# A change to a kernel

A Trainium2 kernel in raw Bass for eight cores. Each change is traced through the code before it is run; then its result is given, and at the end why.

## The inputs

The reference program's inputs, by name, type and shape, before any split over the cores:

~~~text
x: float32 [32, 64, 256]
ctx_2048: float32 [32, 64, 256]
L0_xattn_gamma: float32 [64]
L0_xattn_beta: float32 [64]
L0_xattn_Wq: float32 [512, 64]
L0_xattn_bq: float32 [512]
L0_xattn_Wkv: float32 [1024, 64]
L0_xattn_bkv: float32 [1024]
L0_xattn_Wo: float32 [64, 512]
L0_xattn_bo: float32 [64]
L1_xattn_ln1_w: float32 [256]
L1_xattn_ln1_b: float32 [256]
L1_xattn_ln2_w: float32 [256]
L1_xattn_ln2_b: float32 [256]
L1_xattn_maa_x: float32 [256]
L1_xattn_maa_w: float32 [256]
L1_xattn_maa_k: float32 [256]
L1_xattn_maa_v: float32 [256]
L1_xattn_maa_r: float32 [256]
L1_xattn_maa_g: float32 [256]
L1_xattn_maa_w1: float32 [256, 160]
L1_xattn_maa_w2: float32 [5, 32, 256]
L1_xattn_time_decay: float32 [256]
L1_xattn_decay_w1: float32 [256, 64]
L1_xattn_decay_w2: float32 [64, 256]
L1_xattn_faaaa: float32 [32, 8, 1]
L1_xattn_Wr: float32 [256, 256]
L1_xattn_Wk: float32 [256, 256]
L1_xattn_Wv: float32 [256, 256]
L1_xattn_Wg: float32 [256, 256]
L1_xattn_Wo: float32 [256, 256]
L1_xattn_gn_w: float32 [256]
L1_xattn_gn_b: float32 [256]
L1_xattn_fmaa_k: float32 [256]
L1_xattn_fmaa_r: float32 [256]
L1_xattn_fWk: float32 [256, 256]
L1_xattn_fWr: float32 [256, 256]
L1_xattn_fWv: float32 [256, 256]
~~~

## The kernel

This version passes the check below. Parts that the changes do not touch are left out, as marked.

~~~python
import numpy as np
import concourse.bass as bass
from concourse import mybir
from concourse.alu_op_type import AluOpType as ALU
from contextlib import ExitStack
from typing import Callable, NamedTuple
FP32 = mybir.dt.float32
FR = mybir.dt.float32r
BF16 = mybir.dt.bfloat16
ACT = mybir.ActivationFunctionType
CORES = 8
B_ALL, L, C = 32, 64, 256
B = B_ALL // CORES
P = 128
PAIRS = B // 2
CC = 64
HP = 4
H = 2 * HP
QT = C // P
UNITS = B * HP
T = B * L
TT = T // P
CT = C // P
HS = 8
MAA = 5
MD = 32
DD = 64
EPS = 1e-5
VECTORS = ["ln1_w", "ln1_b", "ln2_w", "ln2_b", "maa_x", "maa_w", "maa_k", "maa_v", "maa_r", "maa_g",
           "time_decay", "faaaa", "gn_w", "gn_b", "fmaa_k", "fmaa_r"]
SQUARES = ["Wr", "Wk", "Wv", "Wg", "Wo", "fWk", "fWr", "fWv"]
FIELDS0 = [("block", P), ("gamma", 1), ("beta", 1), ("wq", HP * CC), ("wk", HP * CC), ("bq", 2 * HP),
           ("wv", HP * CC), ("wo", HP * CC), ("bv", HP), ("bo", 1), ("ident", P)]
FIELDS = [*[(n, CT) for n in VECTORS],
# ... lines 35 to 37 left out
def offsets(fields):
    at, out = 0, {}
    for name, width in fields:
        out[name] = (at, width)
        at += width
    return out, at
OFF, WIDTH = offsets(FIELDS)
OFF0, WIDTH0 = offsets(FIELDS0)
PARTS0 = [0, OFF0["wq"][0], OFF0["wv"][0], WIDTH0]
def build(nc, dram):
    with ExitStack() as es:
        def sb(name, shape, dtype=FP32):
            return es.enter_context(nc.sbuf_tensor(name, shape, dtype))
        def sem(name):
            return es.enter_context(nc.semaphore(name))
        shared = Shared(nc, es, sb, sem)
# ... lines 54 to 57 left out
            def _(sp):
                for layer in (first, second):
                    layer.sync(sp)
            @program.gpsimd
            def _(pool):
                for layer in (first, second):
                    layer.gpsimd(pool)
            @program.vector
            def _(dve):
                for layer in (first, second):
                    layer.vector(dve)
            @program.scalar
            def _(act):
                for layer in (first, second):
                    layer.scalar(act)
            @program.tensor
            def _(pe):
                for layer in (first, second):
                    layer.tensor(pe)
# ... lines 77 to 82 left out
class Shared:
    def __init__(self, nc, es, sb, sem):
        self.psum = es.enter_context(nc.psum_tensor("psum", [P, 8 * 512], FP32))
        self.banks = [self.psum[:, b * 512:(b + 1) * 512] for b in range(8)]
# ... lines 87 to 102 left out
        self.low_product = sem("low_product")
    def par(self, name, *dims):
        at, width = OFF[name]
        v = self.params[:, at:at + width]
        return v.rearrange("p (a b) -> p a b", a=dims[0]) if dims else v
    def keep_clock(self, nc, bank, n):
        for _ in range(n):
            nc.tensor.matmul(bank[:, :], self.idle[:, 0:P], self.idle[:, :], start=True, stop=True)
class Norm:
# ... lines 112 to 123 left out
        self.turned = sem("turned_" + name)
# ... lines 125 to 127 left out
    def moments(self, nc, dve, X, j):
        nc.vector.bn_stats(self.stat[:, j, :], X[:, j, :]).then_inc(self.stats_done, 1)
        dve.wait_ge(self.stats_done, j + 1)
        nc.vector.bn_aggr(self.mom[:, j, :], self.stat[:, j, :]).then_inc(self.moments_done, 1)
    def inverse_std(self, nc, act, eps, j):
        act.wait_ge(self.moments_done, j + 1)
        nc.scalar.activation(self.rstd[:, j:j + 1], self.mom[:, j, 1:2], ACT.Ln, bias=eps[:, 0:1])\
            .then_inc(self.log_done, 1)
        act.wait_ge(self.log_done, j + 1)
        nc.scalar.activation(self.rstd[:, j:j + 1], self.rstd[:, j:j + 1], ACT.Exp, scale=-0.5)\
            .then_inc(self.rstd_done, 1)
    def normalise(self, nc, dve, X, j):
        dve.wait_ge(self.rstd_done, j + 1)
        nc.vector.tensor_scalar(self.xh[:, j, :], X[:, j, :], self.mom[:, j, 0:1], self.rstd[:, j:j + 1],
                                ALU.subtract, ALU.mult).then_inc(self.normalised, 1)
    def turn(self, nc, pe, banks, ident, tokens):
        for j in tokens:
            pe.wait_ge(self.normalised, j + 1)
            for c in range(CT):
                ins = nc.tensor.transpose(banks[c][:, j * P:(j + 1) * P], self.xh[:, j, c * P:(c + 1) * P],
                                          ident[:, :])
                if j == tokens[-1]:
                    ins.then_inc(self.turned, 1)
    def tokens_before(self, c, tokens):
        return by_sample(self.sx[:, c, :])[:, tokens, :], self.xa[:, c, tokens, 0:L], self.xa[:, c, tokens, 1:L + 1]
    def affine(self, nc, act, banks, weight, bias, samples, done=0):
        for c in range(CT):
            act.wait_ge(self.turned, done + c + 1)
            nc.scalar.activation(self.xa[:, c, samples, 1:L + 1], by_sample(banks[c][:, 0:T])[:, samples, :],
                                 ACT.Identity, scale=weight[:, c:c + 1], bias=bias[:, c:c + 1])\
                .then_inc(self.affine_done, 1)
    def diff(self, nc, dve, c, samples, done=0):
        dve.wait_ge(self.affine_done, done + (c + 1 if done else CT))
        dve.wait_ge(self.state_in, 1)
        difference, before, token = self.tokens_before(c, samples)
        nc.vector.tensor_tensor(difference, before, token, ALU.subtract).then_inc(self.diff_done, 1)
def by_sample(t):
    return t.rearrange("p (b l) -> p b l", l=L)
PAIR_SAMPLES = [slice(0, 2), slice(2, 4)]
def low_inputs(nc, dve, shared, pair):
    N1 = shared.norm1
    samples, done = PAIR_SAMPLES[pair], CT * pair
    for c in range(CT):
        N1.diff(nc, dve, c, samples, done)
    for c in range(CT):
        dve.wait_ge(N1.diff_done, done + c + 1)
        difference, _, token = N1.tokens_before(c, samples)
        nc.vector.scalar_tensor_tensor(by_sample(shared.xx[:, c, :])[:, samples, :], difference,
                                       shared.par("maa_x")[:, c:c + 1], token, ALU.mult, ALU.add)\
            .then_inc(shared.low_input, 1)
def low_products(nc, pe, shared, pair, low_banks):
    maa_w1 = shared.par("maa_w1", CT)
    for bank, cols in zip(low_banks, (slice(0, P), slice(P, P + MD))):
        for ci in range(CT):
            pe.wait_ge(shared.low_input, CT * pair + ci + 1)
            ins = nc.tensor.matmul(bank, maa_w1[:, ci, cols], shared.xx[:, ci, pair * P:(pair + 1) * P],
                                   start=ci == 0, stop=ci == CT - 1)
        ins.then_inc(shared.low_product, 1)
def attention(nc, sb, sem, shared, dram):
    banks, X, ident, norm1 = shared.banks, shared.X, shared.ident, shared.norm1
    p0 = sb("params0_sb", [P, WIDTH0])
    def par0(name, *dims):
        at, width = OFF0[name]
        t = p0[:, at:at + width]
        return t.rearrange("p (a b) -> p a b", a=dims[0]) if dims else t
    wq, wk, wv, wo = (par0(n, HP, CC) for n in ("wq", "wk", "wv", "wo"))
    bq, bv, block = par0("bq", HP, 2), par0("bv"), par0("block")
    SCALE = CC ** -0.5
    HALF = [slice(0, CC), slice(CC, P)]
    HALF_PAIRS = [(h, copy) for h in range(2) for copy in range(2)]
    stats = sb("stats", [P, PAIRS, 6])
    moments = sb("moments", [P, PAIRS, 2])
    offset = sb("offset", [P, PAIRS])
    spread = sb("spread_sq", [P, PAIRS])
    rstd = sb("gn_rstd_sb", [P, PAIRS])
    gn_scale = sb("gn_scale", [P, PAIRS])
    shift_neg = sb("shift_neg", [P, PAIRS])
    gn_shift = sb("gn_shift", [P, PAIRS])
    out_bias = sb("out_bias", [P, 1])
    wqk = sb("wqk", [P, HP, 2, CC])
    qq_bias = sb("qq_bias", [P, HP])
    wz = sb("wz", [P, HP, 2, CC])
# ... lines 210 to 213 left out
    PROBS = 2
    probs = sb("probs", [P, PROBS, 2, QT, C])
    neg_max = sb("neg_max", [P, 2, 4])
    sums = sb("sums", [P, 2, 4])
    recip = sb("recip", [P, 2, 4])
    pT = sb("pT", [P, 2, 2, QT, C])
    turned = banks[4:6]
    acc = [banks[6 + s][:, 0:C] for s in range(2)]
    spare = banks[7]
    block_mean, block_var = spare[:, 0:PAIRS], spare[:, PAIRS:2 * PAIRS]
    qk_fold = [b[:, 0:HP * CC].rearrange("p (v c) -> p v c", v=HP) for b in banks[0:2]]
    bias_fold = banks[6][:, 0:2 * HP].rearrange("p (v h) -> p v h", h=2)
    z_fold = [b[:, 0:HP * CC].rearrange("p (v c) -> p v c", v=HP) for b in (spare, banks[6])]
    bias_out = banks[6][:, C:C + 1]
    def scores(g, h):
        return banks[2 * (g % 2) + h]
    def both_scores(g):
        first = shared.psum[:, 4 * (g % 2) * C:4 * (g % 2 + 1) * C]
        return first.rearrange("p (a n) -> p a n", n=C)
    def by_head(bank):
        return bank[:, :].rearrange("p (h c) -> p h c", h=H)
    def blocks(bank):
        return bank[:, :].rearrange("p (b q) -> p b q", q=CC)
    def row_half(g, r):
        return pT[:, g % 2, :, :, :].rearrange("p h k (a r q) -> p (h k a) r q", a=QT, r=2)[:, :, r, :]
    loaded_x = sem("loaded_x")
    loaded0 = [sem(f"loaded0_part{part}") for part in range(3)]
    loaded_cd = [sem("loaded_cd0"), sem("loaded_cd1")]
    loaded_params = sem("loaded_params")
# ... lines 243 to 257 left out
    wqk_by_act = sem("wqk_by_act")
    wqk_by_dve = sem("wqk_by_dve")
    qq_bias_ready = sem("qq_bias_ready")
    wz_by_act = sem("wz_by_act")
    wz_by_dve = sem("wz_by_dve")
    out_bias_ready = sem("out_bias_ready")
    xn_ready = sem("xn_ready")
    scores_ready = sem("scores_ready")
    max_ready = sem("max_ready")
    probs_ready = sem("probs_ready")
    recip_ready = sem("recip_ready")
    norm_ready = sem("norm_ready")
    turned_ready = sem("turned_ready")
    pT_by_act = sem("pT_by_act")
    pT_by_dve = sem("pT_by_dve")
    qq_full = sem("qq_full")
    qq_by_act = sem("qq_by_act")
    qq_by_dve = sem("qq_by_dve")
    z_full = sem("z_full")
    z_by_act = sem("z_by_act")
    z_by_dve = sem("z_by_dve")
    attended = sem("attended")
    first_added = sem("first_added")
    residual_added = sem("residual_added")
    IN_SLOT = {1: ("z", 1), 3: ("qq", 4), 5: ("qq", 5), 6: ("qq", 6), 7: ("qq", 7), 8: ("z", 2), 10: ("z", 3),
               13: ("ln", 0)}
    def product_banks(kind, n):
        if kind == "qq" and n in (1, 3):
            return (banks[2], banks[3]) if n == 1 else (spare, banks[6])
        return turned
    def sync(sp):
        sp.dma_start(X[:, :, :], dram["x_dram"].rearrange("(a s) l n -> (s l) a n", s=2)).then_inc(loaded_x, 16)
        for half in range(2):
            sp.dma_start(cd[HALF[half], :, :], dram["ctx_dram"].rearrange("b l n -> l b n"))\
                .then_inc(loaded_cd[half], 16)
        last = slice(*PARTS0[2:4])
        sp.dma_start(p0[:, last], dram["params0_dram"][:, last]).then_inc(loaded0[2], 16)
        for loaded in (loaded0[1], *loaded_cd, loaded0[2]):
            sp.wait_ge(loaded, 16)
        sp.dma_start(shared.shift[:, :, :, :], dram["shift_dram"]).then_inc(loaded_shift, 16)
        sp.dma_start(shared.state[:, :, :, :], dram["state_dram"]).then_inc(loaded_state, 16)
        sp.dma_start(shared.params[:, :], dram["params_dram"]).then_inc(loaded_params, 16)
    def gpsimd(pool):
        pool.wait_ge(loaded0[2], 16)
        nc.gpsimd.tensor_copy(ident[:, :], par0("ident")).then_inc(ident_copied, 1)
        def normalise(g, h):
            s = g % 2
            pool.wait_ge(recip_ready, 2 * g + h + 1)
            for q in range(QT):
                n = 2 * h + q
                row = probs[:, g % PROBS, h, q, :]
                nc.gpsimd.tensor_scalar(row, row, recip[:, s, n:n + 1], 1.0, ALU.mult, ALU.mult)\
                    .then_inc(norm_ready, 1)
        for g in range(UNITS):
            for h in range(2):
                normalise(g, h)
            if g == UNITS // 2 + 1:
                pool.wait_ge(loaded_shift, 16)
                nc.gpsimd.tensor_copy(norm1.xa[:, :, :, 0], shared.shift[:, 1, :, :]).then_inc(norm1.state_in, 1)
                nc.gpsimd.tensor_copy(shared.norm2.xa[:, :, :, 0], shared.shift[:, 0, :, :])\
                    .then_inc(shared.norm2.state_in, 1)
                pool.wait_ge(loaded_state, 16)
                nc.gpsimd.tensor_copy(shared.a[:, :, :, 0], shared.state.rearrange("p c t b -> p (c t) b"))\
                    .then_inc(shared.constants_ready, 1)
                nc.gpsimd.memset(shared.wd[:, :, :, 0:1], 0.0).then_inc(shared.constants_ready, 1)
                pool.wait_ge(loaded_params, 16)
                at = OFF["gn_w"][0]
                nc.gpsimd.tensor_scalar(shared.gn_half.rearrange("p a c -> p (a c)"),
# ... lines 326 to 333 left out
    def vector(dve):
# ... lines 335 to 346 left out
        dve.wait_ge(gn_offsets, 1)
        nc.vector.tensor_tensor(spread[:, :], offset[:, :], offset[:, :], ALU.mult).then_inc(gn_offsets, 1)
        dve.wait_ge(gn_offsets, 2)
        nc.vector.tensor_tensor(spread[:, :], spread[:, :], var, ALU.add).then_inc(gn_offsets, 1)
        dve.wait_ge(qk_folded, 1)
        nc.vector.tensor_scalar(wqk[:, :, 1, :], qk_fold[1], SCALE, None, ALU.mult).then_inc(wqk_by_dve, 1)
        dve.wait_ge(gn_rstd, 1)
        nc.vector.tensor_scalar(gn_scale[:, :], rstd[:, :], par0("gamma"), None, ALU.mult).then_inc(gn_affine, 1)
        dve.wait_ge(gn_affine, 1)
        nc.vector.tensor_tensor(shift_neg[:, :], gn_scale[:, :], block_mean, ALU.mult).then_inc(gn_affine, 1)
        dve.wait_ge(gn_affine, 2)
        nc.vector.tensor_scalar(gn_shift[:, :], shift_neg[:, :], -1.0, par0("beta"), ALU.mult, ALU.add)\
            .then_inc(gn_affine, 1)
        dve.wait_ge(gn_affine, 3)
        for p in range(PAIRS):
            nc.vector.tensor_scalar(xn[:, p, :], X[:, p, :], gn_scale[:, p:p + 1], gn_shift[:, p:p + 1],
                                    ALU.mult, ALU.add).then_inc(xn_ready, 1)
        dve.wait_ge(bias_folded, 1)
        for h in range(2):
# ... lines 366 to 368 left out
        def row_max(g):
            dve.wait_ge(scores_ready, g + 1)
            nc.vector.tensor_reduce(neg_max[:, g % 2, :], both_scores(g), mybir.AxisListType.X, ALU.max, negate=True)\
                .then_inc(max_ready, 1)
        def invert_sums(g, h):
            s, cols = g % 2, slice(2 * h, 2 * h + 2)
            dve.wait_ge(probs_ready, 4 * g + 2 * h + 2)
            nc.vector.reciprocal(recip[:, s, cols], sums[:, s, cols]).then_inc(recip_ready, 1)
        def take(kind, n):
            bank = product_banks(kind, n)
            if kind == "qq":
                p, v = divmod(n, HP)
                dve.wait_ge(qq_full, n + 1)
                nc.vector.tensor_scalar(qq[:, 2 * p + 1, v, :], bank[1][:, 0:C], qq_bias[:, v:v + 1], None, ALU.add)\
                    .then_inc(qq_by_dve, 1)
            elif kind == "ln":
                dve.wait_ge(norm1.turned, CT)
                nc.vector.tensor_scalar(norm1.xa[:, 1, PAIR_SAMPLES[0], 1:L + 1], by_sample(bank[1][:, 0:P]),
                                        shared.par("ln1_w")[:, 1:2], shared.par("ln1_b")[:, 1:2], ALU.mult, ALU.add)\
                    .then_inc(norm1.affine_done, 1)
            else:
                dve.wait_ge(z_full, n + 1)
                nc.vector.tensor_copy(z[:, n, 1, :, :], by_head(bank[1])).then_inc(z_by_dve, 1)
        def take_pT(g):
            dve.wait_ge(turned_ready, g + 1)
            if g > 1:
                dve.wait_ge(attended, g - 1)
            nc.vector.tensor_copy(row_half(g, 1), blocks(turned[1])).then_inc(pT_by_dve, 1)
        def add_residual(m, part):
            i, s = divmod(m, 2)
            rows = HALF[s]
            if part == 0:
                dve.wait_ge(attended, HP * (m + 1))
                nc.vector.scalar_tensor_tensor(X[rows, i, :], acc[s][0:CC], out_bias[rows, 0:1], X[rows, i, :],
                                               ALU.add, ALU.add).then_inc(first_added, 1)
            else:
                dve.wait_ge(first_added, m + 1)
                nc.vector.tensor_tensor(X[rows, i, :], acc[s][CC:P], X[rows, i, :], ALU.add)\
                    .then_inc(residual_added, 1)
        take("qq", 0)
# ... lines 409 to 411 left out
        dve.wait_ge(z_folded, 1)
        nc.vector.tensor_copy(wz[:, :, 1, :], z_fold[1]).then_inc(wz_by_dve, 1)
        nc.vector.tensor_tensor(out_bias[:, :], par0("bo"), bias_out, ALU.add).then_inc(out_bias_ready, 1)
        invert_sums(0, 0)
        row_max(1)
        invert_sums(0, 1)
        dve.wait_ge(out_bias_ready, 1)
        take("z", 0)
        invert_sums(1, 0)
        take("qq", 3)
        for g in range(UNITS):
            m, v = divmod(g, HP)
            if g > 0:
                take_pT(g - 1)
            if g in IN_SLOT:
                take(*IN_SLOT[g])
            if g + 2 < UNITS:
                row_max(g + 2)
            if g + 1 < UNITS:
                for h in range(2) if g > 0 else (1,):
                    invert_sums(g + 1, h)
            if m > 0 and v in (1, 2):
                add_residual(m - 1, v - 1)
            if m == B - 2 and v == 3:
                dve.wait_ge(residual_added, 2)
                norm1.moments(nc, dve, X, 0)
            if m == B - 1 and v == 0:
                norm1.normalise(nc, dve, X, 0)
        take_pT(UNITS - 1)
        low_inputs(nc, dve, shared, 0)
        for part in range(2):
            add_residual(B - 1, part)
        dve.wait_ge(residual_added, B)
        norm1.moments(nc, dve, X, 1)
        norm1.normalise(nc, dve, X, 1)
    def scalar(act):
        for part in range(2):
            cols = slice(*PARTS0[part:part + 2])
            act.dma_start(p0[:, cols], dram["params0_dram"][:, cols]).then_inc(loaded0[part], 16)
        act.preload_act_table_set("natural_log_exp_and_others")
        act.wait_ge(eps_set, 1)
        act.wait_ge(gn_vars, 1)
# ... lines 454 to 459 left out
        def exps(g, h):
            s = g % 2
            act.wait_ge(max_ready, g + 1)
            if g >= PROBS:
                act.wait_ge(turned_ready, g - PROBS + 1)
            for q in range(QT):
                n = 2 * h + q
                nc.scalar.activation(probs[:, g % PROBS, h, q, :], scores(g, h)[:, q * C:(q + 1) * C], ACT.Exp,
                                     bias=neg_max[:, s, n:n + 1], accum_out=sums[:, s, n:n + 1])\
                    .then_inc(probs_ready, 1)
        def take(kind, n):
            bank = product_banks(kind, n)
            if kind == "qq":
                p, v = divmod(n, HP)
                act.wait_ge(qq_full, n + 1)
                nc.scalar.activation(qq[:, 2 * p, v, :], bank[0][:, 0:C], ACT.Identity, bias=qq_bias[:, v:v + 1])\
                    .then_inc(qq_by_act, 1)
            elif kind == "ln":
                act.wait_ge(norm1.turned, CT)
                nc.scalar.activation(norm1.xa[:, 0, PAIR_SAMPLES[0], 1:L + 1], by_sample(bank[0][:, 0:P]),
                                     ACT.Identity, scale=shared.par("ln1_w")[:, 0:1],
                                     bias=shared.par("ln1_b")[:, 0:1]).then_inc(norm1.affine_done, 1)
            else:
                act.wait_ge(z_full, n + 1)
                nc.scalar.copy(z[:, n, 0, :, :], by_head(bank[0])).then_inc(z_by_act, 1)
        def take_pT(g):
            act.wait_ge(turned_ready, g + 1)
            if g > 1:
                act.wait_ge(attended, g - 1)
            nc.scalar.copy(row_half(g, 0), blocks(turned[0])).then_inc(pT_by_act, 1)
        take("qq", 0)
        take("qq", 1)
        exps(0, 0)
        take("qq", 2)
        exps(0, 1)
        act.wait_ge(z_folded, 1)
        nc.scalar.copy(wz[:, :, 0, :], z_fold[0]).then_inc(wz_by_act, 1)
        exps(1, 0)
        take("z", 0)
        exps(1, 1)
        take("qq", 3)
        for g in range(UNITS):
# ... lines 502 to 514 left out
    def tensor(pe):
# ... lines 516 to 534 left out
        def wait_taken(kind, n):
            if kind == "ln":
                pe.wait_ge(norm1.affine_done, CT)
            else:
                pe.wait_ge(qq_by_act if kind == "qq" else z_by_act, n + 1)
                pe.wait_ge(qq_by_dve if kind == "qq" else z_by_dve, n + 1)
        def product(kind, n):
            bank = product_banks(kind, n)
            if kind == "qq":
                p, v = divmod(n, HP)
                pe.wait_ge(xn_ready, p + 1)
                if n == 0:
                    pe.wait_ge(wqk_by_act, 1)
                    pe.wait_ge(wqk_by_dve, 1)
                for s in range(2):
                    ins = nc.tensor.matmul(bank[s][:, 0:C], wqk[HALF[s], v, :, :], xn[HALF[s], p, :],
                                           start=True, stop=True)
                ins.then_inc(qq_full, 1)
            elif kind == "ln":
                norm1.turn(nc, pe, bank, ident, [0])
            else:
                if n == 0:
                    for loaded in loaded_cd:
                        pe.wait_ge(loaded, 16)
                for k in range(QT):
                    ins = nc.tensor.matmul(bank[k][:, :], cd[HALF[k], n, k * P:(k + 1) * P], wz[HALF[k], :, :, :],
                                           start=True, stop=True)
                ins.then_inc(z_full, 1)
        def score(g):
# ... lines 564 to 572 left out
            if g > 1:
                pe.wait_ge(probs_ready, 4 * (g - 1))
            for q in range(QT):
                for h in range(2):
                    ins = nc.tensor.matmul(scores(g, h)[:, q * C:(q + 1) * C],
                                           qq[HALF[h], m, v, q * P:(q + 1) * P], cd[HALF[h], m, :],
                                           start=True, stop=True)
            ins.then_inc(scores_ready, 1)
        def turn(g):
            if g == 0:
                pe.wait_ge(ident_copied, 1)
                wait_taken("z", 0)
            else:
                pe.wait_ge(pT_by_act, g)
                pe.wait_ge(pT_by_dve, g)
            if g in IN_SLOT:
                wait_taken(*IN_SLOT[g])
            for h in range(2):
                pe.wait_ge(norm_ready, 4 * g + 2 * h + 2)
                for k in range(QT):
                    for q in range(QT):
                        for r, rows in enumerate(HALF):
                            ins = nc.tensor.transpose(blocks(turned[r])[:, (h * QT + k) * QT + q, :],
                                                      probs[rows, g % PROBS, h, q, k * P:(k + 1) * P],
                                                      ident[rows, rows])
            ins.then_inc(turned_ready, 1)
        def attend(g):
            m, v = divmod(g, HP)
            if g == 0:
                pe.wait_ge(qq_by_dve, HP)
            if v == 0:
                pe.wait_ge(z_by_act, m + 1)
                pe.wait_ge(z_by_dve, m + 1)
                if m > 1:
                    pe.wait_ge(residual_added, m - 1)
            pe.wait_ge(pT_by_act, g + 1)
            pe.wait_ge(pT_by_dve, g + 1)
            for k in range(QT):
                for h in range(2):
                    ins = nc.tensor.matmul(acc[m % 2][HALF[h]], z[:, m, k, 2 * v + h, :], pT[:, g % 2, h, k, :],
                                           start=v == 0 and k == 0, stop=v == HP - 1 and k == QT - 1,
                                           skip_group_check=True)
            ins.then_inc(attended, 1)
# ... lines 616 to 631 left out
        score(1)
        pe.wait_ge(probs_ready, 4)
        shared.keep_clock(nc, banks[1], 3)
        pe.wait_ge(wz_by_act, 1)
        pe.wait_ge(wz_by_dve, 1)
        wait_taken("qq", 2)
        product("z", 0)
        pe.wait_ge(out_bias_ready, 1)
        product("qq", 3)
        for g in range(UNITS):
            m, v = divmod(g, HP)
            if g + 2 < UNITS:
                score(g + 2)
            if g in IN_SLOT:
                pe.wait_ge(pT_by_act, g)
                pe.wait_ge(pT_by_dve, g)
                product(*IN_SLOT[g])
            if g > 0:
                attend(g - 1)
            turn(g)
            if g == 0:
                pe.wait_ge(probs_ready, 8)
                shared.keep_clock(nc, banks[2], 3)
        attend(UNITS - 1)
        low_products(nc, pe, shared, 0, low_banks_of(shared, 0))
        shared.keep_clock(nc, banks[0], 7)
    return Layer(sync, gpsimd, vector, scalar, tensor)
def low_banks_of(shared, pair):
    if pair == 0:
        return shared.banks[6][:, 0:P], shared.banks[6][0:MD, P:2 * P]
    return shared.banks[4][:, 0:P], shared.banks[5][0:MD, 0:P]
def rwkv(nc, sb, sem, shared, dram):
    par, banks, X, ident = shared.par, shared.banks, shared.X, shared.ident
    N1, N2, wd, a = shared.norm1, shared.norm2, shared.wd, shared.a
    ones8, mean8, centre8 = par("ones8"), par("mean8"), par("centre8")
    gather = par("gather", HS)
    maa_w1, maa_w2, maa_w2g = par("maa_w1", CT), par("maa_w2", 4), par("maa_w2g")
    decay_w1, decay_w2 = par("decay_w1", CT), par("decay_w2")
    W = {n: par(n, CT) for n in SQUARES}
    vec = {n: par(n) for n in VECTORS}
    low1 = sb("low1", [P, T])
    low2 = sb("low2", [MD, T])
# ... lines 674 to 679 left out
    RING = 6
    LAG = 3
    VRING = 2
# ... lines 683 to 697 left out
    S = {n: sem("l1_" + n) for n in names}
    decay_low = banks[6][0:DD, 0:T]
    bank = [bank[:, 0:T] for bank in banks]
# ... lines 701 to 703 left out
    MIX_BEFORE = {2: 0, 3: 1, 4: 3}
    HALVES = [slice(0, P), slice(P, T)]
    def mix_count(i, c=CT - 1, half=1):
        return CT * i + c + 1 + (2 * CT if half else 0)
    k_bank, v_bank, decay_bank, r_bank = [bank[7], bank[7]], [bank[4], bank[5]], [bank[5], bank[6]], [bank[6], bank[7]]
# ... lines 709 to 714 left out
    VALUES = [(0, slice(0, C), bank[2]), (1, slice(0, P), bank[3][:, 0:P]), (1, slice(P, C), bank[4][:, 0:P])]
    MIX = ("w", "k", "v", "r", "g")
    SRC = {"w": 0, "k": 1, "v": 2, "r": 3, "g": 4}
    MIXED_BY_POOL = ("k", "r")
    STEPS = [(c, t) for c in range(CT) for t in range(HS)]
    NS = len(STEPS)
    RS_BY_DVE = (NS - 1,)
    KV_BY_POOL = (3, 6, 9, 12)
    SPREADS = [0, 1, 3, 2, 4, 6, 5, 7, 9, 8, 10, 12, 11, 13, 14, 15]
    def spread_bank(n):
        return v_banks[SPREADS.index(n) % VRING]
    def kv_before(n):
        return sum(1 for m in range(n + 1) if m not in KV_BY_POOL)
    def wait_spread_taken(engine, n):
        if n in KV_BY_POOL:
            engine.wait_ge(S["spread_copied"], KV_BY_POOL.index(n) + 1)
        else:
            engine.wait_ge(S["kv_by_dve"], kv_before(n))
    def count(step, group):
        return sum(1 for n in range(step + 1) if (n in RS_BY_DVE) == group)
    def wait_rs(engine, n):
        by_dve = n in RS_BY_DVE
        engine.wait_ge(S["rs_by_dve" if by_dve else "rs_by_pool"], count(n, by_dve))
    def wait_mixed(engine, name):
        by_pool = name in MIXED_BY_POOL
        own = [m for m in MIX if (m in MIXED_BY_POOL) == by_pool]
        engine.wait_ge(S["mixed_by_pool" if by_pool else "mixed_by_dve"], own.index(name) + 1)
    def tiles_by_sample(t):
        return t.rearrange("p c (b l) -> p c b l", b=B)
    def sync(sp):
        for b in range(TT):
            sp.wait_ge(S["output_ready"], sum(1 for piece in VALUES if piece[0] <= b))
            sp.dma_start(dram["out_dram"][b], X[:, b, :]).then_inc(S["stored"], 16)
        sp.wait_ge(S["stored"], 16 * TT)
    def gpsimd(pool):
# ... lines 750 to 753 left out
        def products_with_k(n):
            c = STEPS[n][0]
            at = KV_BY_POOL.index(n)
            pool.wait_ge(S["spread_copied"], at + 1)
            pool.wait_ge(S["k_taken"], c + 1)
            nc.gpsimd.tensor_tensor(a[:, n, :, 1:L], by_sample(spread_copy[:, at % 2, :])[:, :, 0:L - 1],
                                    by_sample(k[:, c, :])[:, :, 0:L - 1], ALU.mult).then_inc(S["kv_by_pool"], 1)
        for n, (c, t) in enumerate(STEPS):
            if n + 2 in KV_BY_POOL:
# ... lines 763 to 772 left out
    def vector(dve):
        def mixed(dst, N, weight, c, done, samples):
            nc.vector.scalar_tensor_tensor(by_sample(dst[:, c, :])[:, samples, :],
                                           by_sample(N.sx[:, c, :])[:, samples, :],
                                           vec[weight][:, c:c + 1], N.xa[:, c, samples, 1:L + 1],
                                           ALU.mult, ALU.add).then_inc(done, 1)
        dve.wait_ge(shared.constants_ready, 3 + HS)
        for c in range(CT):
            dve.wait_ge(N1.turned, CT + c + 1)
            nc.vector.tensor_scalar(N1.xa[:, c, PAIR_SAMPLES[1], 1:L + 1], by_sample(turn1[c][:, P:T]),
                                    vec["ln1_w"][:, c:c + 1], vec["ln1_b"][:, c:c + 1], ALU.mult, ALU.add)\
                .then_inc(N1.affine_done, 1)
        low_inputs(nc, dve, shared, 1)
        def add_token(name):
            dve.wait_ge(S["mix_difference"], mix_count(MIX.index(name)))
            x = tiles_by_sample(xj[SRC[name]][:, :, :])
            nc.vector.tensor_tensor(x, x, N1.xa[:, :, :, 1:L + 1], ALU.add).then_inc(S["mixed_by_dve"], 1)
        def mix_difference(i, c, half=None):
            name = MIX[i]
            tokens = slice(0, T) if half is None else HALVES[half]
            dve.wait_ge(S["mix_product"], mix_count(i, c, 0 if half == 0 else 1))
            nc.vector.scalar_tensor_tensor(xj[SRC[name]][:, c, tokens], mix_banks[i][c][:, tokens],
                                           vec["maa_" + name][:, c:c + 1], N1.sx[:, c, tokens],
                                           ALU.add, ALU.mult).then_inc(S["mix_difference"], 1)
        def mix_in(i, half=None):
            for c in range(CT):
                mix_difference(i, c, half)
            if MIX[i] not in MIXED_BY_POOL and half != 0:
                add_token(MIX[i])
# ... lines 802 to 807 left out
        def v_low(c):
            dve.wait_ge(S["v_high"], c + 1)
            nc.vector.tensor_tensor(vlo[:, c, :], v_bank[c], vhi[:, c, :].bitcast(FP32), ALU.subtract)\
                .then_inc(S["v_low"], 1)
        def ruk(c):
            dve.wait_ge(S["r_taken"], c + 1)
            nc.vector.scalar_tensor_tensor(uk[:, c, :], k[:, c, :], vec["faaaa"][:, c:c + 1], r[:, c, :],
                                           ALU.mult, ALU.mult).then_inc(S["ruk_ready"], 1)
        def own_part(c):
            dve.wait_ge(S["ruk_summed"], c + 1)
            dve.wait_ge(S["v_taken"], c + 1)
            nc.vector.tensor_tensor(own[:, c, :], ruk_bank[c], v1[:, c, :], ALU.mult).then_inc(S["own_ready"], 1)
        def gate(c):
            dve.wait_ge(S["gate_tanh"], c + 1)
            nc.vector.scalar_tensor_tensor(g[:, c, :], g[:, c, :], 1.0, gate_bank[c], ALU.add, ALU.mult)\
                .then_inc(S["gate_ready"], 1)
        def place_decay(c):
            dve.wait_ge(S["decay_ready"], c + 1)
            dve.wait_ge(S["v_taken"], 1)
            nc.vector.tensor_copy(decay_in_psum[c], wd[:, c, :, :]).then_inc(S["decay_placed"], 1)
        def products_with_r(n):
            c = STEPS[n][0]
            dve.wait_ge(S["state_ready"], n + 1)
            if n >= RING:
                dve.wait_ge(S["rs_summed"], n - RING + 1)
            nc.vector.tensor_tensor(rs[:, n % RING, :], r[:, c, :], s[:, n % RING, :], ALU.mult)\
                .then_inc(S["rs_by_dve"], 1)
# ... lines 835 to 855 left out
        def group_norm(c, part):
            if part == 0:
                dve.wait_ge(S["group_rstd"], c + 1)
                nc.vector.scalar_tensor_tensor(yd[:, c, :], y[c], shared.gn_half[:, 0, c:c + 1],
                                               rstd[:, c, :], ALU.mult, ALU.mult).then_inc(S["scaled"], 1)
            if part == 1:
                dve.wait_ge(S["scaled"], c + 1)
                dve.wait_ge(S["gate_ready"], c + 1)
                nc.vector.scalar_tensor_tensor(yd[:, c, :], yd[:, c, :], shared.gn_half[:, 1, c:c + 1],
                                               g[:, c, :], ALU.add, ALU.mult).then_inc(S["gated"], 1)
        v_low(0)
        BETWEEN = {0: [lambda: place_decay(0)], 1: [lambda: mix_difference(MAA - 1, 0)], 2: [lambda: mix_difference(MAA - 1, 1)],
# ... lines 868 to 880 left out
        def residual(b):
            dve.wait_ge(S["output_product"], b + 1)
            nc.vector.tensor_tensor(X[:, b, :], output_bank[b], X[:, b, :], ALU.add)\
                .then_inc(S["residual_added"], 1)
# ... lines 885 to 890 left out
        N2.moments(nc, dve, X, 1)
        dve.wait_ge(N2.turned, 2)
        nc.vector.tensor_scalar(N2.xa[:, 1, PAIR_SAMPLES[0], 1:L + 1], by_sample(turn2[0][1][:, 0:P]),
                                vec["ln2_w"][:, 1:2], vec["ln2_b"][:, 1:2], ALU.mult, ALU.add)\
            .then_inc(S["affine_by_dve"], 1)
        def difference(b):
            dve.wait_ge(N2.affine_done, 1 if b == 0 else 1 + CT)
            if b == 0:
                dve.wait_ge(S["affine_by_dve"], 1)
                dve.wait_ge(N2.state_in, 1)
            samples = PAIR_SAMPLES[b]
            nc.vector.tensor_tensor(tiles_by_sample(N2.sx[:, :, :])[:, :, samples, :],
                                    N2.xa[:, :, samples, 0:L], N2.xa[:, :, samples, 1:L + 1],
                                    ALU.subtract).then_inc(N2.diff_done, 1)
        def mixes_of(b):
            dve.wait_ge(N2.diff_done, b + 1)
            for dst, weight, done in ((fk, "fmaa_k", S["key_input"]), (fr, "fmaa_r", S["receptance_input"])):
                for c in range(CT):
                    mixed(dst, N2, weight, c, done, PAIR_SAMPLES[b])
# ... lines 910 to 914 left out
        for b in range(TT):
            dve.wait_ge(S["key_relu"], b + 1)
            nc.vector.tensor_tensor(kk[:, b, :], kk[:, b, :], kk[:, b, :], ALU.mult).then_inc(S["key_squared"], 1)
        def gate_value(n):
            b, cols, bank_cols = VALUES[n]
            dve.wait_ge(S["value_product"], n + 1)
            dve.wait_ge(S["receptance_tanh"], b + 1)
            nc.vector.scalar_tensor_tensor(rr[:, b, cols], rr[:, b, cols], 1.0, bank_cols, ALU.add, ALU.mult)\
                .then_inc(S["value_gated"], 1)
        def add_value(n):
            b, cols, _ = VALUES[n]
            dve.wait_ge(S["value_gated"], n + 1)
            nc.vector.scalar_tensor_tensor(X[:, b, cols], rr[:, b, cols], 0.5, X[:, b, cols], ALU.mult, ALU.add)\
                .then_inc(S["output_ready"], 1)
        gate_value(0)
        add_value(0)
        for part in (gate_value, add_value):
            for n in range(1, len(VALUES)):
                part(n)
    def scalar(act):
        act.preload_act_table(ACT.Tanh)
        for pair in range(PAIRS):
            for n, (low, bank) in enumerate(zip((low1, low2), low_banks_of(shared, pair))):
                act.wait_ge(shared.low_product, 2 if pair == 0 else 2 + n + 1)
                nc.scalar.activation(low[:, pair * P:(pair + 1) * P], bank, ACT.Tanh).then_inc(S["low_tanh"], 1)
        act.wait_ge(S["decay_low"], 1)
        nc.scalar.activation(dh[:, :], decay_low, ACT.Tanh).then_inc(S["decay_tanh"], 1)
        def take(name, c):
            to, bank = {"k": (k, k_bank), "r": (r, r_bank), "v": (v1, v_bank)}[name]
            act.wait_ge(S[name + "_product"], c + 1)
            if name == "v":
                act.wait_ge(S["v_low"], c + 1)
            nc.scalar.copy(to[:, c, :], bank[c]).then_inc(S[name + "_taken"], 1)
        def take_high_v(c):
            act.wait_ge(S["v_product"], c + 1)
            nc.scalar.copy(vhi[:, c, :], v_bank[c]).then_inc(S["v_high"], 1)
        def decay(c):
            act.wait_ge(S["decay_product"], c + 1)
            nc.scalar.activation(we[:, c, :], decay_bank[c], ACT.Exp, bias=vec["time_decay"][:, c:c + 1])\
                .then_inc(S["decay_rate"], 1)
            act.wait_ge(S["decay_rate"], c + 1)
            nc.scalar.activation(wd[:, c, :, 1:L], by_sample(we[:, c, :])[:, :, 0:L - 1], ACT.Exp, scale=-1.0)\
                .then_inc(S["decay_ready"], 1)
        def copy_spread(n):
            at = KV_BY_POOL.index(n)
            act.wait_ge(S["v_spread"], SPREADS.index(n) + 1)
            if at >= 2:
                act.wait_ge(S["kv_by_pool"], at - 1)
            nc.scalar.copy(spread_copy[:, at % 2, :], spread_bank(n)).then_inc(S["spread_copied"], 1)
        def gate_tanh(c):
            act.wait_ge(S["gate_product"], c + 1)
            nc.scalar.activation(g[:, c, :], gate_bank[c], ACT.Tanh, scale=0.5).then_inc(S["gate_tanh"], 1)
# ... lines 967 to 992 left out
        def affine(b, c):
            act.wait_ge(N2.turned, CT * b + c + 1)
            nc.scalar.activation(N2.xa[:, c, PAIR_SAMPLES[b], 1:L + 1],
                                 by_sample(turn2[b][c][:, b * P:(b + 1) * P]), ACT.Identity,
                                 scale=vec["ln2_w"][:, c:c + 1], bias=vec["ln2_b"][:, c:c + 1])\
                .then_inc(N2.affine_done, 1)
# ... lines 999 to 1011 left out
    def tensor(pe):
        def product(bank, w, src, cols):
            for ci in range(CT):
                ins = nc.tensor.matmul(bank, w[:, ci, cols], src[:, ci, :], start=ci == 0, stop=ci == CT - 1)
            return ins
        def tile(c):
            return slice(c * P, (c + 1) * P)
        N1.turn(nc, pe, turn1, ident, [1])
        def mix(i, half=None):
            j = SRC[MIX[i]]
            tokens = slice(0, T) if half is None else HALVES[half]
            w, src = (maa_w2g[0:MD], low2) if j == 4 else (maa_w2[:, j], low1)
            pe.wait_ge(S["low_tanh"], 1 if half == 0 else 4 if j == 4 else 3)
            for c in range(CT):
                if half == 1:
                    pe.wait_ge(S["mix_difference"], mix_count(i, c, 0))
                if i in MIX_BEFORE:
                    pe.wait_ge(S["mix_difference"], mix_count(MIX_BEFORE[i], c))
                nc.tensor.matmul(mix_banks[i][c][:, tokens], w[:, tile(c)], src[:, tokens],
                                 start=True, stop=True).then_inc(S["mix_product"], 1)
        def project(name, c):
            if c == 0:
                wait_mixed(pe, name)
            if name in ("k", "v") and c == 0:
                pe.wait_ge(S["low_tanh"], 2 * PAIRS)
            if (name, c) == ("k", 1):
                pe.wait_ge(S["k_taken"], 1)
# ... lines 1039 to 1044 left out
        def project_decay(c):
            if c == 0:
                pe.wait_ge(S["decay_tanh"], 1)
            else:
                pe.wait_ge(S["r_taken"], 1)
            nc.tensor.matmul(decay_bank[c], decay_w2[0:DD, tile(c)], dh[:, :], start=True, stop=True)\
                .then_inc(S["decay_product"], 1)
        def sum_ruk(c):
            pe.wait_ge(S["ruk_ready"], c + 1)
            if c == 0:
                pe.wait_ge(S["v_taken"], 2)
            else:
                pe.wait_ge(S["own_ready"], 1)
            nc.tensor.matmul(ruk_bank[c], ones8, uk[:, c, :], start=True, stop=True).then_inc(S["ruk_summed"], 1)
        def project_gate(c):
            if c == 0:
                wait_mixed(pe, "g")
                pe.wait_ge(S["decay_rate"], 2)
            else:
                pe.wait_ge(S["r_taken"], 2)
            product(gate_bank[c], W["Wg"], xj[SRC["g"]], tile(c)).then_inc(S["gate_product"], 1)
        def spread_v(at):
            n = SPREADS[at]
            c, t = STEPS[n]
            if at == 0:
                pe.wait_ge(S["mix_difference"], mix_count(2))
            if at >= VRING:
                wait_spread_taken(pe, SPREADS[at - VRING])
            pe.wait_ge(S["v_low"], c + 1)
            nc.tensor.matmul(spread_bank(n), shared.spread[:, t, :], vhi[:, c, :], start=True, stop=False)
            nc.tensor.matmul(spread_bank(n), shared.spread[:, t, :], vlo[:, c, :], start=False, stop=True)\
                .then_inc(S["v_spread"], 1)
        def sum_rs(n):
            c, t = STEPS[n]
            wait_rs(pe, n)
            if n == 0:
                pe.wait_ge(S["mix_difference"], mix_count(MAA - 1))
            nc.tensor.matmul(y[c], gather[:, t, :], rs[:, n % RING, :], start=t == 0, stop=t == HS - 1)\
                .then_inc(S["rs_summed"], 1)
        def add_own(c):
            pe.wait_ge(S["own_ready"], c + 1)
            nc.tensor.matmul(y[c], centre8, own[:, c, :], start=False, stop=False)
        def variance(c):
            pe.wait_ge(S["squared"], c + 1)
            if c == 0:
                pe.wait_ge(S["own_ready"], 2)
            else:
                pe.wait_ge(S["group_log"], 1)
            nc.tensor.matmul(var_bank[c], mean8, sq[:, c, :], start=True, stop=True).then_inc(S["group_var"], 1)
# ... lines 1094 to 1113 left out
        BETWEEN = {0: [lambda: project("k", 1)], 2: [lambda: project("v", 1)], 3: [lambda: project_decay(1)],
# ... lines 1115 to 1128 left out
        def token_product(bank, src, w, done, ready):
            for ci in range(CT):
                pe.wait_ge(ready, ci + 1)
                for b in range(TT):
                    ins = nc.tensor.matmul(bank[b], src[:, ci, b * P:(b + 1) * P], w[:, ci, :],
                                           start=ci == 0, stop=ci == CT - 1)
                    if ci == CT - 1:
                        ins.then_inc(done, 1)
# ... lines 1137 to 1142 left out
        def key(b):
            for c in range(CT):
                for ci in range(CT):
                    if c == 0:
                        pe.wait_ge(S["key_input"], CT * b + ci + 1)
                    ins = nc.tensor.matmul(key_bank[b][:, tile(c)], W["fWk"][:, ci, tile(c)],
                                           fk[:, ci, b * P:(b + 1) * P], start=ci == 0, stop=ci == CT - 1)
            ins.then_inc(S["key_product"], 1)
        def receptance(b):
            pe.wait_ge(S["receptance_input"], CT * (b + 1))
            for ci in range(CT):
                ins = nc.tensor.matmul(receptance_bank[b], fr[:, ci, b * P:(b + 1) * P], W["fWr"][:, ci, :],
                                       start=ci == 0, stop=ci == CT - 1)
            ins.then_inc(S["receptance_product"], 1)
        def value(b, cols, bank_cols):
            pe.wait_ge(S["key_squared"], b + 1)
            for ci in range(CT):
                ins = nc.tensor.matmul(bank_cols, kk[:, b, tile(ci)], W["fWv"][:, ci, cols],
                                       start=ci == 0, stop=ci == CT - 1)
            ins.then_inc(S["value_product"], 1)
# ... lines 1163 to 1168 left out
def constants():
    p = np.arange(P)
    head = p[:, None] // HS == p[None, :] // HS
    spread = np.stack([(head & (p[:, None] % HS == t)) for t in range(HS)], 1).astype(np.float32)
    gather = np.stack([(head & (p[None, :] % HS == t)) for t in range(HS)], 1).astype(np.float32)
    gather = gather - head[:, None, :] / np.float32(HS)
    head = head.astype(np.float32)
    return {"ones8": head,
            "mean8": head / np.float32(HS), "centre8": np.eye(P, dtype=np.float32) - head / np.float32(HS),
            "spread": spread.reshape(P, -1), "gather": gather.reshape(P, -1)}
def constants0():
    p = np.arange(P)
    block = (p[:, None] // CC == p[None, :] // CC).astype(np.float32) / np.float32(CC)
    return {"block": block, "ident": np.eye(P, dtype=np.float32)}
def tiles(a):
    return a.reshape(-1, P, a.shape[1]).transpose(1, 0, 2).reshape(P, -1)
def pack0(inputs):
    def l0(name):
        return np.asarray(inputs["L0_xattn_" + name])
    def twice(a):
        return np.concatenate([a, a], 0)
    def by_head(w):
        pairs = w.reshape(HP, 2, CC, -1)
        full = np.zeros((HP, 2, CC, 2, w.shape[1]), w.dtype)
        for h in range(2):
            full[:, h, :, h] = pairs[:, h]
        return tiles(full.reshape(HP * P, -1))
# ... lines 1196 to 1202 left out
    def l1(name):
        return np.asarray(inputs["L1_xattn_" + name])
    def padded(a):
        full = np.zeros((P, a.shape[1]), a.dtype)
        full[:a.shape[0]] = a
        return full
    def rows_alone(a):
        full = np.zeros((len(a), MD, len(a), C), a.dtype)
        for j, rows in enumerate(a):
            full[j, :, j] = rows
        return full.reshape(P, -1)
# ... lines 1214 to 1220 left out
def kernel(**inputs):
# ... lines 1222 to 1226 left out
    def arrays(core):
        mine = slice(core * B, (core + 1) * B)
        ctx = np.ascontiguousarray(context[mine])
        shift = np.ascontiguousarray(ctx[:, 0:2].reshape(B, 2, CT, P).transpose(3, 1, 2, 0))
        state = np.ascontiguousarray(ctx[:, 2:2 + HS].reshape(B, CT, P, HS).transpose(2, 1, 3, 0))
        return {"x_dram": np.ascontiguousarray(x[mine]), "ctx_dram": ctx, "params_dram": params,
                "params0_dram": params0, "shift_dram": shift, "state_dram": state}
    in_maps = [arrays(core) for core in range(CORES)]
    nc = bacc.Bacc("TRN2", target_bir_lowering=False, num_devices=CORES)
    dram = {n: nc.dram_tensor(n, v.shape, FP32, kind="ExternalInput").ap() for n, v in in_maps[0].items()}
    dram["out_dram"] = nc.dram_tensor("out_dram", (PAIRS, P, C), FP32, kind="ExternalOutput").ap()
# ... lines 1238 to 1241 left out
~~~

## The check

Each version is built for the chip and then run in the instruction-level simulator with its race detector on. The run must end, and the outputs must be finite and agree with the reference within bounds. A version can fail by a data race, a semaphore race, a deadlock, NaN or inf, wrong values, a read of memory that it has not written, or a refusal by the build. The simulator fills memory that was never written with NaN and refuses most reads of bytes that still belong to an earlier tile.

## Change 1, to the kernel above

~~~diff
--- before.py
+++ after.py
@@ -194,6 +194,7 @@
     bq, bv, block = par0("bq", HP, 2), par0("bv"), par0("block")
     SCALE = CC ** -0.5
     HALF = [slice(0, CC), slice(CC, P)]
+    LAST_HEAD = (UNITS - 1, 1)
     HALF_PAIRS = [(h, copy) for h in range(2) for copy in range(2)]
     stats = sb("stats", [P, PAIRS, 6])
     moments = sb("moments", [P, PAIRS, 2])
@@ -227,6 +228,8 @@
     bias_out = banks[6][:, C:C + 1]
     def scores(g, h):
         return banks[2 * (g % 2) + h]
+    def turned_banks(g):
+        return banks[0:2] if g == UNITS - 1 else turned
     def both_scores(g):
         first = shared.psum[:, 4 * (g % 2) * C:4 * (g % 2 + 1) * C]
         return first.rearrange("p (a n) -> p a n", n=C)
@@ -267,6 +270,7 @@
     probs_ready = sem("probs_ready")
     recip_ready = sem("recip_ready")
     norm_ready = sem("norm_ready")
+    last_norm_ready = sem("last_norm_ready")
     turned_ready = sem("turned_ready")
     pT_by_act = sem("pT_by_act")
     pT_by_dve = sem("pT_by_dve")
@@ -310,7 +314,8 @@
                     .then_inc(norm_ready, 1)
         for g in range(UNITS):
             for h in range(2):
-                normalise(g, h)
+                if (g, h) != LAST_HEAD:
+                    normalise(g, h)
             if g == UNITS // 2 + 1:
                 pool.wait_ge(loaded_shift, 16)
                 nc.gpsimd.tensor_copy(norm1.xa[:, :, :, 0], shared.shift[:, 1, :, :]).then_inc(norm1.state_in, 1)
@@ -393,7 +398,14 @@
             dve.wait_ge(turned_ready, g + 1)
             if g > 1:
                 dve.wait_ge(attended, g - 1)
-            nc.vector.tensor_copy(row_half(g, 1), blocks(turned[1])).then_inc(pT_by_dve, 1)
+            nc.vector.tensor_copy(row_half(g, 1), blocks(turned_banks(g)[1])).then_inc(pT_by_dve, 1)
+        def normalise_last_head():
+            g, h = LAST_HEAD
+            dve.wait_ge(recip_ready, 2 * g + h + 1)
+            for q in range(QT):
+                n = 2 * h + q
+                row = probs[:, g % PROBS, h, q, :]
+                nc.vector.tensor_scalar(row, row, recip[:, g % 2, n:n + 1], None, ALU.mult).then_inc(last_norm_ready, 1)
         def add_residual(m, part):
             i, s = divmod(m, 2)
             rows = HALF[s]
@@ -421,6 +433,8 @@
         take("qq", 3)
         for g in range(UNITS):
             m, v = divmod(g, HP)
+            if g == UNITS - 1:
+                normalise_last_head()
             if g > 0:
                 take_pT(g - 1)
             if g in IN_SLOT:
@@ -428,17 +442,20 @@
             if g + 2 < UNITS:
                 row_max(g + 2)
             if g + 1 < UNITS:
+                if g == UNITS - 2:
+                    low_inputs(nc, dve, shared, 0)
                 for h in range(2) if g > 0 else (1,):
                     invert_sums(g + 1, h)
-            if m > 0 and v in (1, 2):
+            if 0 < m < B - 1 and v in (1, 2):
                 add_residual(m - 1, v - 1)
             if m == B - 2 and v == 3:
                 dve.wait_ge(residual_added, 2)
                 norm1.moments(nc, dve, X, 0)
             if m == B - 1 and v == 0:
                 norm1.normalise(nc, dve, X, 0)
+        for part in range(2):
+            add_residual(B - 2, part)
         take_pT(UNITS - 1)
-        low_inputs(nc, dve, shared, 0)
         for part in range(2):
             add_residual(B - 1, part)
         dve.wait_ge(residual_added, B)
@@ -486,7 +503,7 @@
             act.wait_ge(turned_ready, g + 1)
             if g > 1:
                 act.wait_ge(attended, g - 1)
-            nc.scalar.copy(row_half(g, 0), blocks(turned[0])).then_inc(pT_by_act, 1)
+            nc.scalar.copy(row_half(g, 0), blocks(turned_banks(g)[0])).then_inc(pT_by_act, 1)
         take("qq", 0)
         take("qq", 1)
         exps(0, 0)
@@ -582,17 +599,22 @@
             if g == 0:
                 pe.wait_ge(ident_copied, 1)
                 wait_taken("z", 0)
+            elif g == UNITS - 1:
+                pe.wait_ge(probs_ready, 4 * g)
             else:
                 pe.wait_ge(pT_by_act, g)
                 pe.wait_ge(pT_by_dve, g)
             if g in IN_SLOT:
                 wait_taken(*IN_SLOT[g])
             for h in range(2):
-                pe.wait_ge(norm_ready, 4 * g + 2 * h + 2)
+                if (g, h) == LAST_HEAD:
+                    pe.wait_ge(last_norm_ready, QT)
+                else:
+                    pe.wait_ge(norm_ready, 4 * g + 2 * h + 2)
                 for k in range(QT):
                     for q in range(QT):
                         for r, rows in enumerate(HALF):
-                            ins = nc.tensor.transpose(blocks(turned[r])[:, (h * QT + k) * QT + q, :],
+                            ins = nc.tensor.transpose(blocks(turned_banks(g)[r])[:, (h * QT + k) * QT + q, :],
                                                       probs[rows, g % PROBS, h, q, k * P:(k + 1) * P],
                                                       ident[rows, rows])
             ins.then_inc(turned_ready, 1)
@@ -646,19 +668,27 @@
                 pe.wait_ge(pT_by_act, g)
                 pe.wait_ge(pT_by_dve, g)
                 product(*IN_SLOT[g])
-            if g > 0:
+            if g < UNITS - 2:
+                if g > 0:
+                    attend(g - 1)
+                turn(g)
+            elif g == UNITS - 2:
+                turn(g)
                 attend(g - 1)
-            turn(g)
+                pe.wait_ge(probs_ready, 4 * UNITS)
+                low_products(nc, pe, shared, 0, low_banks_of(shared, 0))
+            else:
+                turn(g)
+                attend(g - 1)
             if g == 0:
                 pe.wait_ge(probs_ready, 8)
                 shared.keep_clock(nc, banks[2], 3)
         attend(UNITS - 1)
-        low_products(nc, pe, shared, 0, low_banks_of(shared, 0))
         shared.keep_clock(nc, banks[0], 7)
     return Layer(sync, gpsimd, vector, scalar, tensor)
 def low_banks_of(shared, pair):
     if pair == 0:
-        return shared.banks[6][:, 0:P], shared.banks[6][0:MD, P:2 * P]
+        return shared.banks[2][:, 0:P], shared.banks[3][0:MD, 0:P]
     return shared.banks[4][:, 0:P], shared.banks[5][0:MD, 0:P]
 def rwkv(nc, sb, sem, shared, dram):
     par, banks, X, ident = shared.par, shared.banks, shared.X, shared.ident
@@ -1021,7 +1051,7 @@
             j = SRC[MIX[i]]
             tokens = slice(0, T) if half is None else HALVES[half]
             w, src = (maa_w2g[0:MD], low2) if j == 4 else (maa_w2[:, j], low1)
-            pe.wait_ge(S["low_tanh"], 1 if half == 0 else 4 if j == 4 else 3)
+            pe.wait_ge(S["low_tanh"], 2 if half == 0 else 4 if j == 4 else 3)
             for c in range(CT):
                 if half == 1:
                     pe.wait_ge(S["mix_difference"], mix_count(i, c, 0))
~~~

### Trace

1. The hunks, in order:
 - `LAST_HEAD = (15, 1)`, since B=4, HP=4, UNITS=16.
 - `turned_banks(g)`: banks 0,1 for g=15, else 4,5.
 - New semaphore `last_norm_ready`.
 - Pool skips `normalise(15, 1)`.
 - DVE `take_pT` reads `turned_banks(g)[1]`; new `normalise_last_head` on probs slot 1.
 - DVE loop: last-head normalise at the top of g=15; `low_inputs` moved to g=14; residual of m=2 moved behind the loop.
 - ACT `take_pT` reads `turned_banks(g)[0]`.
 - PE `turn(15)`: the pT waits become `probs_ready >= 60`; h=1 waits `last_norm_ready`.
 - PE loop: at g=14 and 15 turn comes before attend; `low_products` moved to g=14 behind `probs_ready >= 64`.
 - Low banks of pair 0 move from bank 6 to banks 2 and 3.
 - `mix` half 0 waits `low_tanh >= 2` instead of 1.

2. Normalise counts. Pool gives two increments per (g,h): 60 after g=14, 62 after (15,0). `turn(15)` at h=0 asks 4*15+0+2 = 62; at h=1 it asks `last_norm_ready` QT=2, which the two DVE instructions give. `turn(14)` asks 60. At g=0 the values are 2 and 4, unchanged. All are reached, and each semaphore has one incrementing engine.

3. Is the data of the new DVE normalise ready? It waits `recip_ready` 2*15+1+1 = 32. `invert_sums(15,1)` at DVE g=14 is the 32nd increment, and it waited `probs_ready >= 64`, so both the exps of head 1 and the reciprocal have completed. The wait also covers the same-engine read of `recip`, which the Trainium skill's VectorE page says the pipeline flush does not make safe. The in-place row has input and output identical, so there is no shifted overlap. `tensor_scalar(..., None, ALU.mult)` has the form used for `wqk`, and every operand is in SBUF. Pool meanwhile touches only h=0 of the slot. This closes.

4. Who last used banks 0,1 before `turn(15)`? `scores(14,h)` is banks 0 and 1. Their readers are `row_max(14)` on DVE and `exps(14,*)` on ACT. `probs_ready >= 60` means four increments each for g=0..14; `exps(14)` waited `max_ready >= 15`, so the DVE reader is covered transitively. Units before it used the same chain. The wait on pT 15 guarded banks 4,5, which `turn(15)` no longer writes, so its removal leaves nothing open. `turn(14)` keeps `pT_by_act >= 14` and `pT_by_dve >= 14` for banks 4,5.
 The two row halves of `turn(15)` go to different banks (r=0 to 0, r=1 to 1), so no two row tiles share a bank. The transposes are fp32, so pairing of narrow elements does not arise.
 After it, `keep_clock(banks[0], 7)` follows `attend(15)`, which waits pT 16 from ACT and DVE. Their reads of banks 0,1 are finished.

5. Does `pT` stay safe with attend delayed? `take_pT(15)` writes slot 1 and waits `attended >= 14`, meaning `attend(13)`, the last reader of slot 1. `take_pT(14)` waits 13, meaning `attend(12)`. The attend order remains 12, 13, 14, 15, so the counts keep their meaning.

6. Can the reordered queues block each other?
 PE at g=14: `turn(14)` needs norm 60 and pT 14. DVE `take_pT(13)` needs `turned_ready` 14 and `attended` 12, both given by PE g=13 or earlier. `attend(13)` needs pT 14. Then comes `probs_ready >= 64`: `exps(15)` needs `max_ready` 16 (`row_max(15)` at DVE g=13) and `turned_ready` 14. The ACT loop is left out; even if its `exps(15)` came after `take_pT(14)`, that copy needs `turned_ready` 15 and `attended` 13, both already issued by PE.
 `low_products` needs `low_input` 2: DVE at g=14 reaches `low_inputs` after `take_pT(13)`, with no need of later PE work.
 PE g=15: `turn(15)` needs DVE `normalise_last_head`, first in its g=15 iteration, ahead of `take_pT(14)`. `attend(14)` then needs pT 15, which DVE does next from `turned_ready` 15. No cycle.

7. Are the inputs of the earlier `low_inputs` ready? The "ln" slot is g=13: ACT and DVE each increment `affine_done`, so CT=2 is reached; `diff` waits both plus `state_in`. The parameters: Pool waits `loaded_params` in its g=9 iteration, before `norm_ready` of g=10, which reaches PE by `turn(10)` and DVE and ACT by `turned_ready` 11. Hence `maa_x` on DVE and `maa_w1` on PE are loaded. `diff_done` and `low_input` cover `sx` and `xx` for pair 0.

8. Banks 2,3 for the low products. Score 15 sits in 2,3, read by `row_max(15)` and `exps(15)`; 64 covers both. The bank 3 output has partitions 0:32 and columns 0:128. Each group has its own bank, so neither `start` clears the other's bits. `turn(15)` and `keep_clock` go elsewhere.
 Can rwkv overwrite them before ACT's tanh reads? ACT waits `low_product >= 2`, satisfied by pair 0 alone, and increments `low_tanh` to 1 and 2. The visible guard is `mix` half 0 waiting 2, so both reads end before any mix bank is written. The wait is also attainable without pair 1. `N1.turn(nc, pe, turn1, ident, [1])` comes earlier and has no tanh wait. `turn1` and `mix_banks` are defined in left-out lines. `mix_count` puts two half-0 mixes before the second halves (1,2 and 3,4), which suggests four banks apart from those of `turn1`, and pair 1's low banks 4,5 fit a `turn1` there. No printed line shows a clash, but this is the part not fully visible.

9. The delayed residual of m=2. The condition `0 < m < 3` keeps residuals 0 and 1 at m=1 and m=2; residual 2 now runs after g=15. `attend(12)` has m=3 and waits `residual_added >= 2`, giving residuals 0 and 1; accumulator 3 is bank 7, whose former reader was m=1. Closed. `norm1.moments(X, 0)` at g=11 waits 2, already met.
 Residual 2 reads bank 6 from `attended >= 12`. Would something write bank 6 meanwhile? Pair 0 low products formerly did; they now use 2,3. In rwkv PE first waits `normalised >= 2`, which DVE issues after `residual_added >= 4`. That closes bank 6. `first_added` values stay 3 for m=2 and 4 for m=3, and `X` rows for m=2 and m=3 are different halves.

10. Other left-out lines (the start of `tensor`, part of `score`, the ACT loop) are not touched by the diff. The reopened reuse points are each closed: banks 0,1 by `probs_ready >= 60`, banks 2,3 by `probs_ready >= 64`, bank 6 by `normalised >= 2`. The riskiest new access is ACT's tanh of banks 2,3, reaching into the next layer, closed by `low_tanh >= 2` in `mix`, with the residual doubt over the unseen `turn1`. The forecast is a pass.

Verdict before the run: it passes the check (chance of passing: 86 in 100).

### Result

The version passed the check. It also gave the right result on a Trainium2 chip.

## Why change 1 passed

A near version failed with a data race:

~~~text
PsumBankConflict: PSUM bank conflict (core 0): PE WRITE(psum) and the earlier Activation READ(psum) both use PSUM bank 3, partitions 0-31, and nothing orders them: the earlier instruction is Activation instruction #105 and engine PE is only synchronized with Activation instructions through #104.
Prior Instruction I-930 : ACT Activation wait:S[low_product]>=2 out=[dt.float32@low2_set:[[256, 32], [1, 128]]] in=[dt.float32@psum_set+1536:[[4096, 32], [1, 128]], 0, 1, 0] func=ActivationFunctionType.Tanh  update:S[l1_low_tanh]++1
[cut]
~~~

From that version to this one:

~~~diff
--- before.py
+++ after.py
@@ -1052,5 +1052,5 @@
             tokens = slice(0, T) if half is None else HALVES[half]
             w, src = (maa_w2g[0:MD], low2) if j == 4 else (maa_w2[:, j], low1)
-            pe.wait_ge(S["low_tanh"], 1 if half == 0 else 4 if j == 4 else 3)
+            pe.wait_ge(S["low_tanh"], 2 if half == 0 else 4 if j == 4 else 3)
             for c in range(CT):
                 if half == 1:
~~~

Moving the pair-0 low products to `shared.banks[2][:, 0:P], shared.banks[3][0:MD, 0:P]` puts their readers, two ACT Tanh instructions, on banks that the next layer's PE code soon writes. `low_product >= 2` lets both reads start, but PE must not write either bank until the read of that bank has completed. `mix(i, half)` has `pe.wait_ge(S["low_tanh"], 2 if half == 0 ...)`. ACT issues the low1 and low2 tanh in that order, and each adds one, so 2 means both reads are finished.

The near version waited for 1. That covers the low1 data, which the matmul consumes, but not the low2 tanh. Its message fits exactly: PE is synchronized "only" through Activation instruction #104, while #105, a Tanh on bank 3, partitions 0-31, writes `low2_set` and is unordered with a PE write. The PE instruction's id is cut; it is a `mix` matmul with `half=0`, because the only differing line changes the wait before those writes. Which of the half-0 mixes it is cannot be read here, since `mix_banks` is in left-out lines.

The rule is the PSUM page's: two engines on one bank and quadrant must be kept apart, whatever data they use. In the kernel before change 1 both low outputs lay in bank 6, so the early tanh reads touched neither bank 2 nor bank 3, and the wait for 1 passed.

The trace in hindsight. The forecast was right. Step 8 decided it: "The visible guard is `mix` half 0 waiting 2, so both reads end before any mix bank is written", the exact line the near version lacked. 

Step 8 rested partly on a guess, "which suggests four banks apart from those of `turn1`", since `turn1` and `mix_banks` are in left-out lines. The near message confirms a PE write into bank 3, and the pass settles, for the simulator, that `turn1` makes no conflict. The separate chip run gave the right result. Steps 4 and 9 closed the reuse of banks 0, 1 and 6 from printed waits; step 6 leaned on left-out ACT lines, and its no-deadlock finding held.

To carry over. When a PSUM result moves to another bank, check that the next writer of that bank waits for every reader of the moved result, including readers whose output the writer does not use.
